# A change to a kernel

A Trainium2 kernel in Tile for eight cores. Each change is traced through the code before it is run; then its result is given, and at the end why.

## The kernel

This version passes the check below. Lines that stand in the diff are not repeated here, as marked.

~~~python
# ... lines 1 to 3 stand in the diff
from concourse import mybir
BF = mybir.dt.bfloat16
F32 = mybir.dt.float32
# ... lines 7 to 19 stand in the diff
        "L0_ffn_W_gate": (all8, None),
        "L0_ffn_W_down": (all8, None),
    }
def _hadamard(n):
    h = np.ones((1, 1), np.float32)
    while h.shape[0] < n:
# ... lines 26 to 32 stand in the diff
    sel = np.zeros((128, 4, 128), np.float32)
    for r in range(8):
# ... lines 35 to 368 stand in the diff
~~~

## The check

Each version is built for the chip and then run in the instruction-level simulator with its race detector on. The run must end, and the outputs must be finite and agree with the reference within bounds. A version can fail by a data race, a semaphore race, a deadlock, NaN or inf, wrong values, a read of memory that it has not written, or a refusal by the build. The simulator fills memory that was never written with NaN and refuses most reads of bytes that still belong to an earlier tile. Tile gives a tile its slot at its first write; tiles of one tag take their slots in the order in which the code first writes them, while other ready work may be reordered; a deadlock over slots is found when the kernel is built.

## Change 1, to the kernel above

~~~diff
--- before.py
+++ after.py
@@ -1,3 +1,4 @@
+import contextlib
 import numpy as np
 import ml_dtypes
 import concourse.bass as bass
@@ -7,13 +8,13 @@
 ALU = mybir.AluOpType
 ACTF = mybir.ActivationFunctionType
 G8 = [list(range(8))]
-D = 128
 SCALE = 1.0 / float(np.sqrt(128.0))
 def input_shard_spec():
     all8 = ("core_a", "core_b", "hbm")
     grp = ("core_b", "hbm")
     return {
         "L0_attn_x": ("core_a", None, None),
+        "L0_c": ("core_a", None),
         "L0_attn_weight_qkv": (grp, None),
         "L0_attn_weight_proj": (None, grp),
         "L0_ffn_W_up": (all8, None),
@@ -26,7 +27,6 @@
         h = np.block([[h, h], [h, -h]])
     return h
 def _consts():
-    ident = np.eye(128, dtype=np.float32)
     had = _hadamard(128)
     k = np.arange(128)
     mask = np.where(k[None, :] >= k[:, None], 3.0e38, 0.0).astype(np.float32)
@@ -35,334 +35,434 @@
         for p in range(16):
             for blk in range(4):
                 sel[r * 16 + p, blk, (r // 4) * 64 + blk * 16 + p] = 1.0
-    return np.concatenate([ident, had, -had, mask, sel.reshape(128, 512)], axis=1).astype(ml_dtypes.bfloat16)
+    return np.concatenate([mask, had, -had, sel.reshape(128, 512)], axis=1).astype(ml_dtypes.bfloat16)
 def kernel(tc, ins, outs):
     nc = tc.nc
-    x = ins["L0_attn_x"]
     out = outs[0]
+    iddram = nc.inline_tensor(np.eye(128, dtype=np.float32).astype(ml_dtypes.bfloat16), name="kident")
     cdram = nc.inline_tensor(_consts(), name="kconsts")
-    import contextlib
-    es = contextlib.ExitStack()
-    with es:
+    with contextlib.ExitStack() as es:
         cp = es.enter_context(tc.tile_pool(name="const", bufs=1))
         wk = es.enter_context(tc.tile_pool(name="work", bufs=2))
         pp = es.enter_context(tc.tile_pool(name="pp", bufs=4))
-        psS = es.enter_context(tc.psum_pool(name="psS", bufs=2))
-        psO = es.enter_context(tc.psum_pool(name="psO", bufs=1))
+        psS = es.enter_context(tc.psum_pool(name="psS", bufs=3))
+        psO = es.enter_context(tc.psum_pool(name="psO", bufs=3))
         psM = es.enter_context(tc.psum_pool(name="psM", bufs=2))
-        def smallps(name="m"):
-            return psM.tile([128, 512], F32, name=name, tag="m")
+        es.enter_context(tc.manual_schedule())
+        def mps(name="m", dt=F32, w=512):
+            return psM.tile([128, w], dt, name=name, tag="m")
+        def sps(name="s", dt=F32, w=512):
+            return psS.tile([128, w], dt, name=name, tag="s")
+        def ops(name="o", dt=F32, w=258):
+            return psO.tile([128, w], dt, name=name, tag="o")
         xt = cp.tile([128, 8, 256], BF, name="xt")
-        xr = x[0].rearrange("(t p) f -> p t f", p=128)
-        for j in range(4):
-            nc.sync.dma_start(out=xt[:, 2 * j:2 * j + 2, :], in_=xr[:, 2 * j:2 * j + 2, :])
-        kc = cp.tile([128, 1024], BF, name="kc")
-        nc.scalar.dma_start(out=kc[:], in_=cdram[:, :])
-        ident = kc[:, 0:128]
+        xr = ins["L0_attn_x"][0].rearrange("(t p) f -> p t f", p=128)
+        cc2 = cp.tile([128, 2], BF, name="cc2")
+        ident = cp.tile([128, 128], BF, name="ident")
+        wm = cp.tile([128, 2, 1536], BF, name="wm")
+        wmr = ins["L0_wmod"].rearrange("(t p) f -> p t f", p=128)
+        wq = cp.tile([128, 6, 256], BF, name="wq")
+        kc = cp.tile([128, 896], BF, name="kc")
+        mask = kc[:, 0:128]
         had = kc[:, 128:256]
         nhad = kc[:, 256:384]
-        mask = kc[:, 384:512]
-        sel = kc[:, 512:1024].rearrange("p (b t) -> p b t", b=4)
-        wq = cp.tile([128, 6, 256], BF, name="wq")
-        nc.scalar.dma_start(out=wq[:], in_=ins["L0_attn_weight_qkv"].rearrange("(t p) f -> p t f", p=128))
-        wm = cp.tile([128, 2, 1536], BF, name="wm")
-        wmr = ins["L0_wmod"].rearrange("(t p) f -> p t f", p=128)
-        pid = nc.gpsimd.partition_id()
-        rows = cp.tile([24, 128], BF, name="rows")
-        cr = ins["L0_c"]
-        nc.gpsimd.dma_start(out=rows[0:4, :], in_=cr.rearrange("b (t f) -> (b t) f", f=128))
-        bsel = pid // 4
-        crr = cr.rearrange("b (t f) -> (b t) f", f=128)
-        nc.gpsimd.dma_start(out=rows[4:6, :], in_=crr[bass.ds(bsel * 2, 2), :])
-        nc.gpsimd.dma_start(out=wm[:, :, 0:512], in_=wmr[:, :, 0:512])
-        ws = ins["L0_ffn_Wscale_ug"].rearrange("(t f) -> t f", f=128)
-        nc.gpsimd.dma_start(out=rows[6:7, :], in_=ws[bass.ds(pid, 1), :])
-        nc.gpsimd.dma_start(out=rows[7:8, :], in_=ws[bass.ds(pid + 8, 1), :])
-        nc.sync.dma_start(out=rows[8:16, :], in_=ins["L0_ffn_SU_dp"].rearrange("(t f) -> t f", f=128))
-        nc.sync.dma_start(out=rows[16:18, :], in_=ins["L0_ffn_SU_ug"].rearrange("(t f) -> t f", f=128))
-        nc.sync.dma_start(out=rows[18:20, :], in_=ins["L0_ffn_Wscale_dp"].rearrange("(t f) -> t f", f=128))
-        nc.gpsimd.dma_start(out=wm[:, :, 512:1536], in_=wmr[:, :, 512:1536])
+        sel = kc[:, 384:896].rearrange("p (b t) -> p b t", b=4)
+        rows = cp.tile([14, 128], BF, name="rows")
         wug = cp.tile([128, 2, 256], BF, name="wug")
+        wdn = cp.tile([32, 1024], BF, name="wdn")
+        wp = cp.tile([128, 2, 512], BF, name="wp")
+        nc.sync.dma_start(out=xt[:, 0:2, :], in_=xr[:, 0:2, :])
+        nc.sync.dma_start(out=cc2[:], in_=ins["L0_c"][0].rearrange("(t p) -> p t", p=128))
+        nc.sync.dma_start(out=wm[:, :, 0:512], in_=wmr[:, :, 0:512])
+        nc.sync.dma_start(out=ident[:], in_=iddram[:, :])
+        nc.sync.dma_start(out=xt[:, 2:4, :], in_=xr[:, 2:4, :])
+        nc.sync.dma_start(out=wq[:], in_=ins["L0_attn_weight_qkv"].rearrange("(t p) f -> p t f", p=128))
+        nc.sync.dma_start(out=xt[:, 4:8, :], in_=xr[:, 4:8, :])
+        nc.sync.dma_start(out=kc[:], in_=cdram[:, :])
+        nc.sync.dma_start(out=wm[:, :, 512:1536], in_=wmr[:, :, 512:1536])
+        nc.sync.dma_start(out=rows[0:8, :], in_=ins["L0_ffn_SU_dp"].rearrange("(t f) -> t f", f=128))
+        nc.sync.dma_start(out=rows[8:10, :], in_=ins["L0_ffn_SU_ug"].rearrange("(t f) -> t f", f=128))
+        nc.sync.dma_start(out=rows[10:12, :], in_=ins["L0_ffn_Wscale_dp"].rearrange("(t f) -> t f", f=128))
+        pid = nc.sync.partition_id()
+        ws = ins["L0_ffn_Wscale_ug"].rearrange("(u t f) -> u t f", u=2, f=128)
+        nc.sync.dma_start(out=rows[12:14, :], in_=ws[:, bass.ds(pid, 1), :].rearrange("u t f -> (u t) f"))
+        nc.sync.dma_start(out=wp[:], in_=ins["L0_attn_weight_proj"].rearrange("(t p) f -> p t f", p=128))
         nc.sync.dma_start(out=wug[:, 0, :], in_=ins["L0_ffn_W_up"][:, :])
         nc.sync.dma_start(out=wug[:, 1, :], in_=ins["L0_ffn_W_gate"][:, :])
-        wdn = cp.tile([32, 1024], BF, name="wdn")
         nc.sync.dma_start(out=wdn[:], in_=ins["L0_ffn_W_down"][:, :])
-        wp = cp.tile([128, 2, 512], BF, name="wp")
-        nc.sync.dma_start(out=wp[:], in_=ins["L0_attn_weight_proj"].rearrange("(t p) f -> p t f", p=128))
-        nhalf = cp.tile([128, 8], F32, name="nhalf")
-        nc.gpsimd.memset(nhalf[:], -0.5)
-        ones = cp.tile([128, 128], BF, name="ones")
-        nc.vector.memset(ones[:], 1.0)
+        wrm = cp.tile([128, 512], BF, name="wrm")
+        nc.vector.memset(wrm[:], 0.0)
+        tl = cp.tile([128, 1], F32, name="tl")
+        nc.scalar.activation(tl[:], wrm[:, 0:1], ACTF.Tanh)
         vS = cp.tile([128, 8, 130], BF, name="vS")
         nc.vector.memset(vS[:, :, 128:130], 1.0)
-        ps = psM.tile([128, 512], BF, name="rt", tag="m")
-        nc.tensor.transpose(ps[:, 0:20], rows[0:20, :], kc[0:20, 0:20])
-        vec = cp.tile([128, 20], F32, name="vec")
-        nc.vector.tensor_copy(vec[:], ps[:, 0:20])
-        th = cp.tile([128, 6], F32, name="th")
-        nc.scalar.activation(th[:], vec[:, 0:6], ACTF.Tanh, scale=0.5)
-        sc1 = cp.tile([128, 6], F32, name="sc1")
-        nc.vector.scalar_tensor_tensor(sc1[:], th[:], 1.0, vec[:, 0:6], ALU.add, ALU.mult)
-        scT = cp.tile([128, 2, 3], BF, name="scT")
-        nc.vector.tensor_scalar(scT[:].rearrange("p t b -> p b t"), sc1[:].rearrange("p (b t) -> p b t", t=2), 0.5, None, ALU.mult)
-        scB = cp.tile([128, 2, 2, 64], BF, name="scB")
-        nc.gpsimd.tensor_copy(scB[:], scT[:, :, 0:2].unsqueeze(3).broadcast_to([128, 2, 2, 64]))
-        modT = cp.tile([128, 10, 3], F32, name="modT")
-        for part, blks in ((0, range(0, 4)), (1, range(4, 10))):
-            ps = smallps()
-            for n, o in enumerate(blks):
-                for t in range(2):
-                    nc.tensor.matmul(ps[:, 3 * n:3 * n + 3], lhsT=wm[:, t, o * 128:o * 128 + 128], rhs=scT[:, t, :], start=(t == 0), stop=(t == 1))
-            n = len(blks)
-            o0 = blks[0]
-            nc.vector.tensor_copy(modT[:, o0:o0 + n, :], ps[:, 0:3 * n].rearrange("p (o b) -> p o b", b=3))
-            if part == 0:
-                g1a = cp.tile([128, 2], F32, name="g1a")
-                nc.vector.tensor_scalar(g1a[:], modT[:, 2:4, 2], 1.0, None, ALU.add)
-        wqT = cp.tile([128, 2, 768], BF, name="wqT")
-        for t in range(2):
-            ps = psS.tile([128, 1024], BF, name="wt", tag="s")
-            for m in range(6):
-                nc.tensor.transpose(ps[:, m * 128:m * 128 + 128], wq[:, m, t * 128:t * 128 + 128], ident)
-            if t == 0:
-                nc.scalar.copy(wqT[:, t, :], ps[:, 0:768])
-            else:
-                nc.vector.tensor_copy(wqT[:, t, :], ps[:, 0:768])
+        def warm(n, w=512):
+            ps = mps("warm")
+            for _ in range(n):
+                nc.tensor.matmul(ps[:, 0:w], lhsT=wrm[:, 0:128], rhs=wrm[:, 0:w], start=True, stop=True)
+        warm(10)
         stats = cp.tile([128, 8, 6], F32, name="stats")
         mv = cp.tile([128, 8, 2], F32, name="mv")
         rstd = cp.tile([128, 8], F32, name="rstd")
         ve = cp.tile([128, 8], F32, name="ve")
+        nhalf = cp.tile([128, 8], F32, name="nhalf")
+        nc.gpsimd.memset(nhalf[:], -0.5)
+        nmr = cp.tile([128, 8], F32, name="nmr")
         xn = cp.tile([128, 8, 256], BF, name="xn")
         hT = cp.tile([128, 2, 1024], BF, name="hT")
         qT = cp.tile([128, 8, 4, 128], BF, name="qT")
         kT = cp.tile([128, 1024], BF, name="kT")
-        def ln_pair(j):
+        wqT = cp.tile([128, 2, 768], BF, name="wqT")
+        modT = cp.tile([128, 12], F32, name="modT")
+        g1a = cp.tile([128, 2], F32, name="g1a")
+        def ln_stats(j):
             for t in (2 * j, 2 * j + 1):
                 nc.vector.bn_stats(stats[:, t, :], xt[:, t, :])
+            for t in (2 * j, 2 * j + 1):
                 nc.vector.bn_aggr(mv[:, t, :], stats[:, t, :])
             s = slice(2 * j, 2 * j + 2)
             nc.vector.tensor_scalar(ve[:, s], mv[:, s, 1], 1e-5, None, ALU.add)
             nc.gpsimd.tensor_tensor(rstd[:, s], ve[:, s], nhalf[:, s], ALU.pow)
-            for t in (2 * j, 2 * j + 1):
-                nc.vector.tensor_scalar(xn[:, t, :], xt[:, t, :], mv[:, t, 0:1], rstd[:, t:t + 1], ALU.subtract, ALU.mult)
-            ps = psM.tile([128, 2, 256], BF, name="xT", tag="m")
-            for f in range(2):
-                for u in range(2):
-                    nc.tensor.transpose(ps[:, f, u * 128:u * 128 + 128], xn[:, 2 * j + u, f * 128:f * 128 + 128], ident)
-            for f in range(2):
-                dst = hT[:, f, j * 256:j * 256 + 256]
-                if f == 0:
-                    nc.scalar.activation(dst, ps[:, f, :], ACTF.Identity, scale=g1a[:, f:f + 1], bias=modT[:, f, 2:3])
-                else:
-                    nc.vector.tensor_scalar(dst, ps[:, f, :], g1a[:, f:f + 1], modT[:, f, 2:3], ALU.mult, ALU.add)
-        def qkv_half(hf):
+        def ln_norm(j):
+            t0, t1 = 2 * j, 2 * j + 1
+            nc.vector.scalar_tensor_tensor(nmr[:, t1:t1 + 1], mv[:, t1, 0:1], -1.0, rstd[:, t1:t1 + 1], ALU.mult, ALU.mult)
+            nc.scalar.activation(xn[:, t1, :], xt[:, t1, :], ACTF.Identity, scale=rstd[:, t1:t1 + 1], bias=nmr[:, t1:t1 + 1])
+            nc.vector.tensor_scalar(xn[:, t0, :], xt[:, t0, :], mv[:, t0, 0:1], rstd[:, t0:t0 + 1], ALU.subtract, ALU.mult)
+        def ln_transpose(j):
+            ps = mps("xT", BF)
+            for u in range(2):
+                for f in range(2):
+                    nc.tensor.transpose(ps[:, f * 256 + u * 128:f * 256 + u * 128 + 128], xn[:, 2 * j + u, f * 128:f * 128 + 128], ident[:])
+            nc.scalar.activation(hT[:, 0, j * 256:j * 256 + 256], ps[:, 0:256], ACTF.Identity, scale=g1a[:, 0:1], bias=modT[:, 0:1])
+            nc.vector.tensor_scalar(hT[:, 1, j * 256:j * 256 + 256], ps[:, 256:512], g1a[:, 1:2], modT[:, 1:2], ALU.mult, ALU.add)
+        def k_half(hf):
             tok = slice(hf * 512, hf * 512 + 512)
-            ps = psS.tile([128, 1024], F32, name="kv", tag="s")
+            ps = sps("k")
             for t in range(2):
-                nc.tensor.matmul(ps[:, 0:512], lhsT=wqT[:, t, 512:640], rhs=hT[:, t, tok], start=(t == 0), stop=(t == 1))
+                nc.tensor.matmul(ps[:], lhsT=wqT[:, t, 512:640], rhs=hT[:, t, tok], start=(t == 0), stop=(t == 1))
+            nc.vector.tensor_copy(kT[:, tok], ps[:])
+        def q_half(hf, h):
+            tok = slice(hf * 512, hf * 512 + 512)
+            ps = sps("q")
+            for t in range(2):
+                nc.tensor.matmul(ps[:], lhsT=wqT[:, t, h * 128:h * 128 + 128], rhs=hT[:, t, tok], start=(t == 0), stop=(t == 1))
+            dst = qT[:, 4 * hf:4 * hf + 4, h, :]
+            src = ps[:].rearrange("p (b q) -> p b q", b=4)
+            if h % 2 == 0:
+                nc.scalar.copy(dst, src)
+            else:
+                nc.vector.tensor_copy(dst, src)
+        def v_half(hf):
+            ps = sps("v")
             for m in range(4):
                 for t in range(2):
-                    nc.tensor.matmul(ps[:, 512 + m * 128:640 + m * 128], lhsT=hT[:, t, hf * 512 + m * 128:hf * 512 + m * 128 + 128], rhs=wqT[:, t, 640:768], start=(t == 0), stop=(t == 1))
-            nc.vector.tensor_copy(kT[:, tok], ps[:, 0:512])
-            nc.scalar.copy(vS[:, 4 * hf:4 * hf + 4, 0:128], ps[:, 512:1024].rearrange("p (m d) -> p m d", m=4))
-            for pr in range(2):
-                ps = psS.tile([128, 1024], F32, name="q", tag="s")
-                for h in range(2):
-                    for t in range(2):
-                        hh = 2 * pr + h
-                        nc.tensor.matmul(ps[:, h * 512:h * 512 + 512], lhsT=wqT[:, t, hh * 128:hh * 128 + 128], rhs=hT[:, t, tok], start=(t == 0), stop=(t == 1))
-                dst = qT[:, 4 * hf:4 * hf + 4, 2 * pr:2 * pr + 2, :].rearrange("p b h q -> p h b q")
-                src = ps[:].rearrange("p (h b q) -> p h b q", h=2, b=4)
-                if pr == 0:
-                    nc.scalar.copy(dst, src)
-                else:
-                    nc.vector.tensor_copy(dst, src)
-        for j in range(2):
-            ln_pair(j)
-        qkv_half(0)
-        for j in range(2, 4):
-            ln_pair(j)
-        qkv_half(1)
-        dg = cp.tile([128, 2, 128], BF, name="dg")
-        for u in range(2):
-            nc.vector.tensor_scalar(dg[:, u, :], ident, vec[:, 6 + u:7 + u], None, ALU.mult)
-        ps = smallps()
+                    nc.tensor.matmul(ps[:, m * 128:m * 128 + 128], lhsT=hT[:, t, hf * 512 + m * 128:hf * 512 + m * 128 + 128], rhs=wqT[:, t, 640:768], start=(t == 0), stop=(t == 1))
+            nc.scalar.copy(vS[:, 4 * hf:4 * hf + 4, 0:128], ps[:].rearrange("p (m d) -> p m d", m=4))
+        ln_stats(0)
+        ch = cp.tile([128, 2], F32, name="ch")
+        nc.vector.tensor_scalar(ch[:], cc2[:], 0.5, None, ALU.mult)
+        th = cp.tile([128, 2], F32, name="th")
+        nc.scalar.activation(th[:], cc2[:], ACTF.Tanh, scale=0.5)
+        scT = cp.tile([128, 2], BF, name="scT")
+        nc.vector.scalar_tensor_tensor(scT[:], th[:], 1.0, ch[:], ALU.add, ALU.mult)
+        ps = mps("mod1")
+        for o in range(4):
+            for t in range(2):
+                nc.tensor.matmul(ps[:, o:o + 1], lhsT=wm[:, t, o * 128:o * 128 + 128], rhs=scT[:, t:t + 1], start=(t == 0), stop=(t == 1))
+        ln_norm(0)
+        ln_stats(1)
+        nc.vector.tensor_scalar(g1a[:], ps[:, 2:4], 1.0, None, ALU.add)
+        nc.vector.tensor_copy(modT[:, 0:4], ps[:, 0:4])
+        ln_transpose(0)
+        ln_norm(1)
         for t in range(2):
-            for u in range(2):
-                nc.tensor.matmul(ps[:, t * 256 + u * 128:t * 256 + u * 128 + 128], lhsT=wug[:, u, t * 128:t * 128 + 128], rhs=dg[:, u, :], start=True, stop=True)
-        wt1 = cp.tile([128, 2, 256], BF, name="wt1")
-        nc.scalar.copy(wt1[:], ps[:].rearrange("p (t f) -> p t f", t=2))
-        pay = cp.tile([128, 768], BF, name="pay")
-        ps = smallps()
-        for a in range(2):
-            for t in range(2):
-                nc.tensor.matmul(ps[:, a * 256:a * 256 + 256], lhsT=(nhad if a == 1 and t == 1 else had), rhs=wt1[:, t, :], start=(t == 0), stop=(t == 1))
-        for a in range(2):
-            nc.vector.tensor_scalar(pay[:, a * 256:a * 256 + 256], ps[:, a * 256:a * 256 + 256], vec[:, 16 + a:17 + a], 1.0 / 16.0, ALU.mult, ALU.mult)
-        ps = psM.tile([128, 256], BF, name="wdt", tag="m")
-        for b in range(8):
-            nc.tensor.transpose(ps[:, b * 32:b * 32 + 32], wdn[:, b * 128:b * 128 + 128], kc[0:32, 0:32])
-        wd1 = cp.tile([128, 256], BF, name="wd1")
-        nc.scalar.copy(wd1[:], ps[:])
-        ps = smallps()
-        nc.tensor.matmul(ps[:, 0:256], lhsT=had, rhs=wd1[:], start=True, stop=True)
-        bt = [cp.tile([128, 8, 32], F32, name="bt%d" % s) for s in range(4)]
-        nc.scalar.mul(bt[0][:].rearrange("p b o -> p (b o)"), ps[:, 0:256], 1.0 / 64.0)
-        for s in range(3):
-            src = bt[s][:].rearrange("p (a c d) o -> p c a (d o)", c=2, d=1 << s)
-            dst = bt[s + 1][:].rearrange("p (a c d) o -> p c a (d o)", c=2, d=1 << s)
-            nc.vector.tensor_add(dst[:, 0], src[:, 0], src[:, 1])
-            nc.vector.tensor_sub(dst[:, 1], src[:, 0], src[:, 1])
-        nc.vector.tensor_tensor(pay[:, 512:768].rearrange("p (b o) -> p b o", b=8), bt[3][:], vec[:, 8:16].unsqueeze(2).broadcast_to([128, 8, 32]), ALU.mult)
-        wall = cp.tile([128, 8, 768], BF, name="wall")
-        with tc.collective(replica_groups=G8, shared_outs=[wall[:]], sems=1) as cc:
-            (recv,) = cc.sems
-            inc = cc.remote_dma_broadcast_einops(wall[:], pay[:], remote_sem=recv, repeat="R p f -> S p R f")
-            cc.wait_inc(recv, inc, acquire=[wall[:]])
+            ps = ops("wt", BF, 768)
+            for m in range(6):
+                nc.tensor.transpose(ps[:, m * 128:m * 128 + 128], wq[:, m, t * 128:t * 128 + 128], ident[:])
+            if t == 0:
+                nc.scalar.copy(wqT[:, t, :], ps[:])
+            else:
+                nc.vector.tensor_copy(wqT[:, t, :], ps[:])
+        ln_transpose(1)
+        ln_stats(2)
+        k_half(0)
+        q_half(0, 0)
+        q_half(0, 1)
+        ln_norm(2)
+        ln_stats(3)
+        q_half(0, 2)
+        q_half(0, 3)
+        ln_transpose(2)
+        ln_norm(3)
+        v_half(0)
+        vec = cp.tile([128, 14], F32, name="vec")
+        def t_vec():
+            ps = mps("vt", BF, 16)
+            nc.tensor.transpose(ps[:, 0:14], rows[:], ident[0:14, 0:14])
+            nc.vector.tensor_copy(vec[:], ps[:, 0:14])
         def clamp_gate(dst, src, tmp):
             nc.vector.tensor_scalar(tmp, src, 0.0, 2.0, ALU.is_ge, ALU.mult)
             nc.vector.tensor_scalar(tmp, tmp, -1.0, None, ALU.add)
             nc.vector.tensor_tensor(dst, src, tmp, ALU.mult)
             nc.vector.scalar_tensor_tensor(dst, dst, 0.25, tmp, ALU.max, ALU.mult)
-        ga = cp.tile([128, 2], F32, name="ga")
-        gt = cp.tile([128, 2], F32, name="gt")
-        clamp_gate(ga[:], modT[:, 4:6, 2], gt[:])
+        gate = cp.tile([128, 12], F32, name="gate")
+        gtmp = cp.tile([128, 12], F32, name="gtmp")
         dga = cp.tile([128, 2, 128], BF, name="dga")
-        for t in range(2):
-            nc.vector.tensor_scalar(dga[:, t, :], ident, ga[:, t:t + 1], None, ALU.mult)
+        pay = cp.tile([128, 784], BF, name="pay")
+        nc.vector.memset(pay[:, 780:784], 0.0)
+        def t_mod():
+            ps = mps("mod2")
+            for o in range(4, 12):
+                for t in range(2):
+                    nc.tensor.matmul(ps[:, o:o + 1], lhsT=wm[:, t, o * 128:o * 128 + 128], rhs=scT[:, t:t + 1], start=(t == 0), stop=(t == 1))
+            nc.vector.tensor_copy(modT[:, 4:12], ps[:, 4:12])
+            clamp_gate(gate[:, 4:12], modT[:, 4:12], gtmp[:, 4:12])
+            for t in range(2):
+                nc.vector.tensor_scalar(dga[:, t, :], ident[:], gate[:, 4 + t:5 + t], None, ALU.mult)
+        def t_payx():
+            gw = wk.tile([128, 6], F32, name="gw")
+            nc.vector.tensor_scalar(gw[:, 0:2], modT[:, 8:10], 1.0, None, ALU.add)
+            nc.vector.tensor_copy(gw[:, 2:4], modT[:, 6:8])
+            nc.vector.tensor_mul(gw[:, 4:6], gate[:, 10:12], vec[:, 10:12])
+            nc.vector.tensor_copy(pay[:, 768:774], gw[:])
+            nc.vector.tensor_tensor(pay[:, 774:780], gw[:], pay[:, 768:774], ALU.subtract)
         wpT = cp.tile([128, 4, 256], BF, name="wpT")
-        for pr in range(2):
-            ps = smallps()
+        def t_wp(pr):
+            ps = mps("wpt")
             for h in range(2):
                 for t in range(2):
                     nc.tensor.matmul(ps[:, h * 256 + t * 128:h * 256 + t * 128 + 128], lhsT=wp[:, t, (2 * pr + h) * 128:(2 * pr + h) * 128 + 128], rhs=dga[:, t, :], start=True, stop=True)
-            nc.scalar.copy(wpT[:, 2 * pr:2 * pr + 2, :], ps[:].rearrange("p (h f) -> p h f", h=2))
-        g1b = cp.tile([128, 2, 2], F32, name="g1b")
-        nc.vector.tensor_scalar(g1b[:], modT[:, 8:10, 0:2], 1.0, None, ALU.add)
-        dws = cp.tile([128, 2, 128], BF, name="dws")
-        for t in range(2):
-            nc.vector.tensor_scalar(dws[:, t, :], ident, vec[:, 18 + t:19 + t], None, ALU.mult)
-        ps = smallps()
-        for t in range(2):
-            nc.tensor.matmul(ps[:, 0:256], lhsT=scB[:, t].rearrange("p b q -> p (b q)"), rhs=wm[:, t, 1280:1536], start=(t == 0), stop=(t == 1))
-        for t in range(2):
-            nc.tensor.matmul(ps[:, 256 + t * 128:384 + t * 128], lhsT=ones[:], rhs=dws[:, t, :], start=True, stop=True)
-        gb0 = cp.tile([128, 512], F32, name="gb0")
-        nc.scalar.copy(gb0[:], ps[:])
+            nc.vector.tensor_copy(wpT[:, 2 * pr:2 * pr + 2, :], ps[:].rearrange("p (h f) -> p h f", h=2))
+        dg = cp.tile([128, 2, 128], BF, name="dg")
+        wt1 = cp.tile([128, 2, 256], BF, name="wt1")
+        wd1 = cp.tile([128, 256], BF, name="wd1")
+        bt = [cp.tile([128, 8, 32], F32, name="bt%d" % s) for s in range(4)]
+        wall = cp.tile([128, 8, 784], BF, name="wall")
+        def t_dg():
+            for u in range(2):
+                nc.vector.tensor_scalar(dg[:, u, :], ident[:], vec[:, 12 + u:13 + u], None, ALU.mult)
+        def t_wt1():
+            ps = mps("wt1p")
+            for t in range(2):
+                for u in range(2):
+                    nc.tensor.matmul(ps[:, t * 256 + u * 128:t * 256 + u * 128 + 128], lhsT=wug[:, u, t * 128:t * 128 + 128], rhs=dg[:, u, :], start=True, stop=True)
+            nc.vector.tensor_copy(wt1[:], ps[:].rearrange("p (t f) -> p t f", t=2))
+        def t_wdt():
+            ps = mps("wdt", BF, 256)
+            for b in range(8):
+                nc.tensor.transpose(ps[:, b * 32:b * 32 + 32], wdn[:, b * 128:b * 128 + 128], ident[0:32, 0:32])
+            nc.vector.tensor_copy(wd1[:], ps[:])
+        def t_wh():
+            ps = mps("wh")
+            for a in range(2):
+                for t in range(2):
+                    nc.tensor.matmul(ps[:, a * 256:a * 256 + 256], lhsT=(nhad if a == 1 and t == 1 else had), rhs=wt1[:, t, :], start=(t == 0), stop=(t == 1))
+            for a in range(2):
+                nc.vector.tensor_scalar(pay[:, a * 256:a * 256 + 256], ps[:, a * 256:a * 256 + 256], vec[:, 8 + a:9 + a], 1.0 / 16.0, ALU.mult, ALU.mult)
+        def t_wdh():
+            ps = mps("wdh", F32, 256)
+            nc.tensor.matmul(ps[:], lhsT=had, rhs=wd1[:], start=True, stop=True)
+            nc.vector.tensor_scalar(bt[0][:].rearrange("p b o -> p (b o)"), ps[:], 1.0 / 64.0, None, ALU.mult)
+            for s in range(3):
+                src = bt[s][:].rearrange("p (a c d) o -> p c a (d o)", c=2, d=1 << s)
+                dst = bt[s + 1][:].rearrange("p (a c d) o -> p c a (d o)", c=2, d=1 << s)
+                nc.gpsimd.tensor_tensor(dst[:, 0], src[:, 0], src[:, 1], ALU.add)
+                nc.gpsimd.tensor_tensor(dst[:, 1], src[:, 0], src[:, 1], ALU.subtract)
+            nc.gpsimd.tensor_tensor(pay[:, 512:768].rearrange("p (b o) -> p b o", b=8), bt[3][:], vec[:, 0:8].unsqueeze(2).broadcast_to([128, 8, 32]), ALU.mult)
+        def exch(dst, src, **pat):
+            with tc.collective(replica_groups=G8, shared_outs=[dst], sems=1) as cc:
+                (recv,) = cc.sems
+                inc = cc.remote_dma_broadcast_einops(dst, src, remote_sem=recv, **pat)
+                cc.wait_inc(recv, inc, acquire=[dst])
+        def t_wgather():
+            exch(wall[:], pay[:], repeat="R p f -> S p R f")
         GB = cp.tile([128, 256], F32, name="GB")
-        gbt = cp.tile([128, 256], F32, name="gbt")
-        clamp_gate(GB[:], gb0[:, 0:256], gbt[:])
-        nc.vector.tensor_mul(GB[:], GB[:], gb0[:, 256:512])
-        lsum = cp.tile([128, 8, 4], F32, name="lsum")
-        def attn_block(i, part, slot):
-            o = psO.tile([128, 2, 512], F32, name="o", tag="o")
-            n = i + 1
-            pairs = [(k, min(k + 2, n)) for k in range(0, n, 2)]
-            for k0, k1 in pairs:
-                s = psS.tile([128, 1024], F32, name="s", tag="s")
-                for k in range(k0, k1):
-                    nc.tensor.matmul(s[:, (k - k0) * 512:(k - k0) * 512 + 512], lhsT=kT[:, k * 128:k * 128 + 128], rhs=qT[:, i].rearrange("p h q -> p (h q)"), start=True, stop=True)
-                w = (k1 - k0) * 512
-                p = pp.tile([128, 1024], BF, name="p", tag="p")
-                nc.scalar.activation(p[:, 0:w], s[:, 0:w], ACTF.Exp, scale=SCALE)
-                if k1 == n:
-                    dsl = p[:, w - 512:w].rearrange("p (h q) -> p h q", h=4)
-                    nc.vector.tensor_tensor(dsl, dsl, mask.unsqueeze(1).broadcast_to([128, 4, 128]), ALU.min)
-                for k in range(k0, k1):
-                    for h in range(4):
-                        nc.tensor.matmul(o[:, h // 2, (h % 2) * 129:(h % 2) * 129 + 129], lhsT=p[:, (k - k0) * 512 + h * 128:(k - k0) * 512 + h * 128 + 128], rhs=vS[:, k, 0:129], start=(k == 0 and h % 2 == 0), stop=(k == n - 1 and h % 2 == 1), skip_group_check=True)
-            ov = o[:, :, 0:258].rearrange("p j (h d) -> p j h d", h=2)
-            nc.vector.tensor_copy(lsum[:, i].rearrange("p (j h) -> p j h", j=2), ov[:, :, :, 128])
-            rl = wk.tile([128, 4], F32, name="rl", tag="rl")
-            nc.vector.reciprocal(rl[:], lsum[:, i])
-            on = wk.tile([128, 4, 128], BF, name="on", tag="on")
-            for j in range(2):
-                nc.vector.tensor_tensor(on[:, 2 * j:2 * j + 2, :], ov[:, j, :, 0:128], rl[:, 2 * j:2 * j + 2].unsqueeze(2).broadcast_to([128, 2, 128]), ALU.mult)
-            pt = psM.tile([128, 4, 128], BF, name="oT", tag="m")
+        gcol = cp.tile([128, 2, 4, 64], BF, name="gcol")
+        mx = cp.tile([128, 2, 4], F32, name="mx")
+        def t_gcol():
+            nc.vector.tensor_tensor(mx[:], wall[:, 0:8:4, 768:772], wall[:, 0:8:4, 774:778], ALU.add)
+            for b in range(2):
+                for hl in range(2):
+                    nc.gpsimd.tensor_copy(gcol[:, b, 2 * hl:2 * hl + 2], wall[:, 4 * b, 772 + 6 * hl:774 + 6 * hl].unsqueeze(2).broadcast_to([128, 2, 64]))
+        def t_GB():
+            ps = mps("gb", F32, 256)
+            for b in range(2):
+                for t in range(2):
+                    for hl in range(2):
+                        nc.tensor.matmul(ps[64 * b:64 * b + 64, t * 128:t * 128 + 128], lhsT=gcol[:, b, 2 * hl + t, :], rhs=ident[:], start=(hl == 0), stop=(hl == 1))
+            nc.scalar.copy(GB[:], ps[:])
+        rl = cp.tile([128, 8, 4], F32, name="rl")
+        part = [cp.tile([128, 4, 256], BF, name="part%d" % c) for c in range(2)]
+        rec = [cp.tile([128, 1024], BF, name="rec%d" % c) for c in range(2)]
+        order = [3, 0, 1, 2, 4, 5, 6, 7]
+        units = []
+        for i in order:
+            ks = [i] + list(range(i))
+            for n, k in enumerate(ks):
+                units.append((i, k, n == 0, n == len(ks) - 1))
+        P = {}
+        O = {}
+        def emit_qk(u):
+            i, k, first, last = units[u]
+            s = sps()
+            nc.tensor.matmul(s[:], lhsT=kT[:, k * 128:k * 128 + 128], rhs=qT[:, i].rearrange("p h q -> p (h q)"), start=True, stop=True)
+            p = pp.tile([128, 4, 128], BF, name="p", tag="p")
+            nc.scalar.activation(p[:].rearrange("p h q -> p (h q)"), s[:], ACTF.Exp, scale=SCALE)
+            if k == i:
+                nc.vector.tensor_tensor(p[:], p[:], mask.unsqueeze(1).broadcast_to([128, 4, 128]), ALU.min)
+            P[u] = p
+        def emit_pv(u):
+            i, k, first, last = units[u]
+            if first:
+                O[i] = [ops(), ops()]
+            p = P.pop(u)
             for h in range(4):
-                nc.tensor.transpose(pt[:, h, :], on[:, h, :], ident)
+                o = O[i][h // 2]
+                nc.tensor.matmul(o[:, (h % 2) * 129:(h % 2) * 129 + 129], lhsT=p[:, h, :], rhs=vS[:, k, 0:129], start=(first and h % 2 == 0), stop=(last and h % 2 == 1), skip_group_check=True)
+            if last:
+                on = wk.tile([128, 4, 128], BF, name="on", tag="on")
+                for j in range(2):
+                    ov = O[i][j][:].rearrange("p (h d) -> p h d", h=2)
+                    nc.vector.reciprocal(rl[:, i, 2 * j:2 * j + 2], ov[:, :, 128])
+                    nc.vector.tensor_tensor(on[:, 2 * j:2 * j + 2, :], ov[:, :, 0:128], rl[:, i, 2 * j:2 * j + 2].unsqueeze(2).broadcast_to([128, 2, 128]), ALU.mult)
+                return on
+        def emit_tr(i, on):
+            pt = mps("oT", BF)
+            for h in range(4):
+                nc.tensor.transpose(pt[:, h * 128:h * 128 + 128], on[:, h, :], ident[:])
             ot = wk.tile([128, 4, 128], BF, name="ot", tag="ot")
-            nc.vector.tensor_copy(ot[:], pt[:])
-            pj = smallps("pj")
+            nc.scalar.copy(ot[:].rearrange("p h q -> p (h q)"), pt[:])
+            return ot
+        def emit_proj(i, ot):
+            pj = mps("pj", F32, 256)
             for h in range(4):
-                nc.tensor.matmul(pj[:, 0:256], lhsT=ot[:, h, :], rhs=wpT[:, h, :], start=(h == 0), stop=(h == 3))
-            nc.vector.scalar_tensor_tensor(part[:, slot, :], xt[:, i, :], 0.25, pj[:, 0:256], ALU.mult, ALU.add)
-        def exchange(part, recvt):
-            with tc.collective(replica_groups=G8, shared_outs=[recvt[:]], sems=1) as cc:
-                (recv,) = cc.sems
-                inc = cc.remote_dma_broadcast_einops(recvt[:], part[:].rearrange("p b f -> p (b f)"), remote_sem=recv, rearrange="R (S p) f -> S (R p) f")
-                cc.wait_inc(recv, inc, acquire=[recvt[:]])
-        def ffn(recvt, c):
-            px = smallps("x1")
-            rv = recvt[:].rearrange("p (b f) -> p b f", b=4)
-            for b in range(4):
-                nc.tensor.matmul(px[:, 0:256], lhsT=sel[:, b, :], rhs=rv[:, b, :], start=(b == 0), stop=(b == 3))
-            x1 = wk.tile([128, 256], F32, name="x1", tag="x1")
-            nc.scalar.copy(x1[:], px[:, 0:256])
-            st = wk.tile([128, 6], F32, name="st", tag="st")
-            m2 = wk.tile([128, 2], F32, name="m2", tag="m2")
-            nc.vector.bn_stats(st[:], px[:, 0:256])
-            nc.vector.bn_aggr(m2[:], st[:])
-            v2 = wk.tile([128, 2], F32, name="v2", tag="v2")
-            nc.vector.tensor_scalar(v2[:, 0:1], m2[:, 1:2], 1e-5, None, ALU.add)
-            nc.gpsimd.tensor_tensor(v2[:, 1:2], v2[:, 0:1], nhalf[:, 0:1], ALU.pow)
-            xn2 = wk.tile([128, 256], BF, name="xn2", tag="xn2")
-            nc.vector.tensor_scalar(xn2[:], px[:, 0:256], m2[:, 0:1], v2[:, 1:2], ALU.subtract, ALU.mult)
-            pt = psM.tile([128, 2, 128], BF, name="x2T", tag="m")
-            for t in range(2):
-                nc.tensor.transpose(pt[:, t, :], xn2[:, t * 128:t * 128 + 128], ident)
-            h2 = wk.tile([128, 2, 128], BF, name="h2", tag="h2")
-            for t in range(2):
-                for b in range(2):
-                    nc.vector.tensor_scalar(h2[:, t, b * 64:b * 64 + 64], pt[:, t, b * 64:b * 64 + 64], g1b[:, t, b:b + 1], modT[:, 6 + t, b:b + 1], ALU.mult, ALU.add)
-            gT = wk.tile([128, 8, 128], BF, name="gT", tag="gT")
-            for hf in range(2):
-                pg = smallps("pg")
-                pu = smallps("pu")
-                for r in range(4):
-                    R = hf * 4 + r
-                    for t in range(2):
-                        nc.tensor.matmul(pg[:, r * 128:r * 128 + 128], lhsT=wall[:, R, t * 256 + 128:t * 256 + 256], rhs=h2[:, t, :], start=(t == 0), stop=(t == 1))
-                for r in range(4):
-                    R = hf * 4 + r
-                    for t in range(2):
-                        nc.tensor.matmul(pu[:, r * 128:r * 128 + 128], lhsT=wall[:, R, t * 256:t * 256 + 128], rhs=h2[:, t, :], start=(t == 0), stop=(t == 1))
+                nc.tensor.matmul(pj[:], lhsT=ot[:, h, :], rhs=wpT[:, h, :], start=(h == 0), stop=(h == 3))
+            nc.vector.scalar_tensor_tensor(part[i // 4][:, i % 4, :], xt[:, i, :], 0.25, pj[:], ALU.mult, ALU.add)
+        class Ffn:
+            def __init__(self, c):
+                self.c = c
+            def sel(self):
+                px = mps("x1", F32, 256)
+                rv = rec[self.c][:].rearrange("p (b f) -> p b f", b=4)
+                for b in range(4):
+                    nc.tensor.matmul(px[:], lhsT=sel[:, b, :], rhs=rv[:, b, :], start=(b == 0), stop=(b == 3))
+                st = wk.tile([128, 6], F32, name="st", tag="st")
+                m2 = wk.tile([128, 4], F32, name="m2", tag="m2")
+                nc.vector.bn_stats(st[:], px[:])
+                nc.vector.bn_aggr(m2[:, 0:2], st[:])
+                nc.vector.tensor_scalar(m2[:, 3:4], m2[:, 1:2], 1e-5, None, ALU.add)
+                nc.gpsimd.tensor_tensor(m2[:, 2:3], m2[:, 3:4], nhalf[:, 0:1], ALU.pow)
+                self.x1 = wk.tile([128, 256], F32, name="x1", tag="x1")
+                nc.scalar.copy(self.x1[:], px[:])
+                self.xn2 = wk.tile([128, 256], BF, name="xn2", tag="xn2")
+                nc.vector.tensor_scalar(self.xn2[:], self.x1[:], m2[:, 0:1], m2[:, 2:3], ALU.subtract, ALU.mult)
+            def tr(self):
+                pt = mps("x2T", BF, 256)
+                for t in range(2):
+                    nc.tensor.transpose(pt[:, t * 128:t * 128 + 128], self.xn2[:, t * 128:t * 128 + 128], ident[:])
+                self.h2 = wk.tile([128, 2, 128], BF, name="h2", tag="h2")
+                for t in range(2):
+                    for b in range(2):
+                        wx = mx[:, b, :]
+                        src = pt[:, t * 128 + b * 64:t * 128 + b * 64 + 64]
+                        dst = self.h2[:, t, b * 64:b * 64 + 64]
+                        if t == 0:
+                            nc.scalar.activation(dst, src, ACTF.Identity, scale=wx[:, t:t + 1], bias=wx[:, 2 + t:3 + t])
+                        else:
+                            nc.vector.tensor_scalar(dst, src, wx[:, t:t + 1], wx[:, 2 + t:3 + t], ALU.mult, ALU.add)
+                self.gT = wk.tile([128, 8, 128], BF, name="gT", tag="gT")
+            def ug(self, hf):
+                pg = sps("pg")
+                pu = sps("pu")
+                for dst, off in ((pg, 128), (pu, 0)):
+                    for r in range(4):
+                        R = hf * 4 + r
+                        for t in range(2):
+                            nc.tensor.matmul(dst[:, r * 128:r * 128 + 128], lhsT=wall[:, R, t * 256 + off:t * 256 + off + 128], rhs=self.h2[:, t, :], start=(t == 0), stop=(t == 1))
                 tg = wk.tile([128, 512], F32, name="tg", tag="tg")
                 nc.scalar.activation(tg[:], pg[:], ACTF.Tanh, scale=0.5)
                 sg = wk.tile([128, 512], F32, name="sg", tag="sg")
                 nc.vector.scalar_tensor_tensor(sg[:], tg[:], 1.0, pg[:], ALU.add, ALU.mult)
-                nc.vector.tensor_tensor(gT[:, hf * 4:hf * 4 + 4, :].rearrange("p r q -> p (r q)"), sg[:], pu[:], ALU.mult)
-            py = smallps("py")
-            for k in range(8):
-                nc.tensor.matmul(py[:, 0:256].rearrange("p (r o) -> p r o", r=8), lhsT=gT[:, k, :], rhs=wall[:, :, 512 + k * 32:544 + k * 32], start=(k == 0), stop=(k == 7))
-            y1 = wk.tile([128, 256], F32, name="y1", tag="y1")
-            nc.vector.tensor_tensor(y1[:], py[:, 0:256], GB[:], ALU.mult)
-            yo = wk.tile([128, 256], BF, name="yo", tag="yo")
-            nc.vector.tensor_tensor(yo[:], y1[:], x1[:], ALU.add)
-            return yo
-        def gather_out(yo, c):
-            ev = cp.tile([128, 8, 256], BF, name="ev%d" % c)
-            with tc.collective(replica_groups=G8, shared_outs=[ev[:]], sems=1) as cc:
-                (recv,) = cc.sems
-                inc = cc.remote_dma_broadcast_einops(ev[:], yo[:], remote_sem=recv, repeat="R p f -> S p R f")
-                cc.wait_inc(recv, inc, acquire=[ev[:]])
-            for b in range(2):
-                for blk in range(4):
-                    t0 = (4 * (1 - c) + blk) * 128
-                    dst = out[b, t0:t0 + 128, :].rearrange("(r p) f -> p r f", r=8)
-                    eng = nc.sync if blk % 2 == 0 else nc.scalar
-                    eng.dma_start(out=dst, in_=ev[b * 64 + blk * 16:b * 64 + blk * 16 + 16])
-        partA = cp.tile([128, 4, 256], BF, name="partA")
-        partB = cp.tile([128, 4, 256], BF, name="partB")
-        recA = cp.tile([128, 1024], BF, name="recA")
-        recB = cp.tile([128, 1024], BF, name="recB")
-        for i in range(4, 8):
-            attn_block(i, partA, i - 4)
-        exchange(partA, recA)
-        for i in range(0, 4):
-            attn_block(i, partB, i)
-        exchange(partB, recB)
-        yA = ffn(recA, 0)
-        gather_out(yA, 0)
-        yB = ffn(recB, 1)
-        gather_out(yB, 1)
+                nc.vector.tensor_tensor(self.gT[:, hf * 4:hf * 4 + 4, :].rearrange("p r q -> p (r q)"), sg[:], pu[:], ALU.mult)
+            def down(self):
+                py = mps("py", F32, 256)
+                for k in range(8):
+                    nc.tensor.matmul(py[:].rearrange("p (r o) -> p r o", r=8), lhsT=self.gT[:, k, :], rhs=wall[:, :, 512 + k * 32:544 + k * 32], start=(k == 0), stop=(k == 7))
+                y1 = wk.tile([128, 256], F32, name="y1", tag="y1")
+                nc.vector.tensor_tensor(y1[:], py[:], GB[:], ALU.mult)
+                self.yo = wk.tile([128, 256], BF, name="yo", tag="yo")
+                nc.vector.tensor_tensor(self.yo[:], y1[:], self.x1[:], ALU.add)
+            def gather(self):
+                c = self.c
+                ev = cp.tile([128, 8, 256], BF, name="ev%d" % c)
+                exch(ev[:], self.yo[:], repeat="R p f -> S p R f")
+                for b in range(2):
+                    dst = out[b, c * 512:c * 512 + 512, :].rearrange("(q r) f -> q r f", r=8)
+                    eng = nc.sync if b == 0 else nc.scalar
+                    eng.dma_start(out=dst, in_=ev[b * 64:b * 64 + 64])
+        fa, fb = Ffn(0), Ffn(1)
+        nu = len(units)
+        todo = {u: [] for u in range(nu + 12)}
+        def at(u, f):
+            todo[u].append(f)
+        at(0, lambda: ln_transpose(3))
+        at(0, t_vec)
+        at(1, lambda: k_half(1))
+        at(1, t_mod)
+        at(2, lambda: q_half(1, 0))
+        at(3, lambda: q_half(1, 1))
+        at(3, lambda: t_wp(0))
+        at(4, lambda: t_wp(1))
+        at(4, lambda: q_half(1, 2))
+        at(5, lambda: q_half(1, 3))
+        at(6, lambda: v_half(1))
+        at(7, t_dg)
+        at(9, t_wt1)
+        at(10, t_wdt)
+        at(12, t_wh)
+        at(13, t_wdh)
+        at(13, t_payx)
+        UA = 9 + 5
+        at(UA + 2, t_wgather)
+        at(26, fa.sel)
+        at(29, t_gcol)
+        at(31, t_GB)
+        at(33, fa.tr)
+        emit_qk(0)
+        emit_qk(1)
+        for u in range(nu):
+            if u + 2 < nu:
+                emit_qk(u + 2)
+            on = emit_pv(u)
+            if on is not None:
+                i = units[u][0]
+                cell = {}
+                def f_tr(i=i, on=on, cell=cell):
+                    cell["ot"] = emit_tr(i, on)
+                def f_pj(i=i, cell=cell):
+                    emit_proj(i, cell["ot"])
+                if u < nu - 1:
+                    at(u + 3, f_tr)
+                    at(u + 5, f_pj)
+                    if u == 9:
+                        at(u + 5, lambda: exch(rec[0][:], part[0][:].rearrange("p b f -> p (b f)"), rearrange="R (p S) f -> S (R p) f"))
+                else:
+                    last = (f_tr, f_pj)
+            for f in todo[u]:
+                f()
+        for u in range(nu, nu + 12):
+            for f in todo[u]:
+                f()
+        fa.ug(0)
+        last[0]()
+        fa.ug(1)
+        last[1]()
+        exch(rec[1][:], part[1][:].rearrange("p b f -> p (b f)"), rearrange="R (p S) f -> S (R p) f")
+        fa.down()
+        fb.sel()
+        fa.gather()
+        fb.tr()
+        fb.ug(0)
+        fb.ug(1)
+        fb.down()
+        fb.gather()
~~~

### Trace

1. Hunks in order.
 - Imports: `contextlib` moves to the top and `D` goes. `L0_c` becomes sharded on `core_a`.
 - `_consts`: identity goes to its own `kident`; `kc` is now mask, had, -had, sel, 896 wide.
 - Pools: psS 3, psO 3, psM 2, with tags s, o, m; `manual_schedule()` entered.
 - Loads: all on sync; `cc2`, and `rows` at 14 rows.
 - LN, modulation and QKV are split into helpers.
 - Payload grows to 784 columns, carrying modulation columns; `gcol`, `GB` and `mx` come from `wall`.
 - Attention becomes a unit pipeline with `todo` lists.
 - Exchange uses `(p S)`; FFN becomes a class; the output store is reshaped.

2. PSUM room. The largest m and s tiles are 512 F32, 2048 bytes, one bank. The o tag holds 258 F32 (1032 bytes) or 768 BF (1536 bytes), one bank. 3+3+2 = 8 banks, exactly the eight the Trainium skill gives on its PSUM page. It fits.

3. Constants. `mask = kc[:, 0:128]`, had at 128, -had at 256, sel at 384:896. The concatenation is `[mask, had, -had, sel]`: 128*3+512 = 896. Slices match.

4. `rows`: 0:8 SU_dp, 8:10 SU_ug, 10:12 Wscale_dp, 12:14 Wscale_ug. All 14 rows are written before the transpose with `ident[0:14, 0:14]`. Readers: `vec[:, 8 + a]` (SU_ug), `vec[:, 12 + u]` (ug scale), `vec[:, 10:12]`, `vec[:, 0:8]`: each on its own rows. The ug load, `ws[:, bass.ds(pid, 1), :]`, gives flat rows pid and 8+pid, as the old two loads did. Grouping `(u t)` with t of size 1 keeps one stride of 1024 elements. Legal on what is printed.

5. Does a moved DMA cast? The skill allows a cast only from GpSimd. `wm`, `L0_c` and Wscale_ug move to sync. The sibling Wscale_dp and all the other weights already went through sync into BF tiles, but the dtype of `L0_c` and `L0_wmod` is not printed. Nothing printed shows a cast.

6. Modulation. `L0_c` per core is one row; `cc2` is [128, 2]; `scT` = (tanh(c/2)+1)*c/2, the silu. In mod1 each column o opens with start at t=0 and closes at t=1. The next start clears bits only, not data, so finished columns survive. `modT[:, 0:4]` and `g1a` are read from `ps` before `ln_transpose(0)`. The warm tile is written and never read; that leaves no reader to wait for.

7. Payload: 768:774 hold bf16 of (1+scale2, shift2, gate2*Wscale), 774:780 the remainder, 780:784 zeros. Nothing is unwritten. `mx` adds 768:772 to 774:778 of ranks 0 and 4, one per batch: scale in 0:2, shift in 2:4, as `wx[:, t]` and `wx[:, 2 + t]` read. `gcol` takes 772:774 and 778:780. In `t_GB`, `gcol` [128, 64] against ident gives g[j] on partitions 64b..64b+63; hl 0 starts, hl 1 adds. Output starts 0 and 64 are legal column tiles.

8. Token mapping. `"R (p S) f -> S (R p) f"` sends token p*8+S to core S, landing at partition R*16+p. `sel` maps it to (R//4)*64+blk*16+p. The store views tokens as `(q r)`, r=8, with q = blk*16+p and r = source core: token blk*128+p*8+S. Consistent. `part[0]` holds i = 0..3 and goes to `out[b, 0:512]`, which is c*512 for c=0.

9. Units: block 3 is u0-3, block 0 u4, block 1 u5-6, block 2 u7-9, block 4 u10-14, then 15-20, 21-27, 28-35; nu = 36. Operands: `qk(10)` is emitted at u=8, after `k_half(1)` at 1 and `q_half(1,3)` at 5. `pv(10)` follows `v_half(1)` at 6. `wpT` is written at 3 and 4; the first projection is at 8. The exchange at 14 is appended after the projection of block 2, also at 14; blocks 3, 0 and 1 project at 8, 9 and 11. All four slots of `part[0]` are written.

10. p tiles: when `qk(u+2)` is emitted, u and u+1 are still live: three of four slots. Accumulators: block 3 takes o slots 0 and 1, block 0 takes 2 and 0; the vector reads of block 3 precede. Only h even on the first unit starts; h odd finds cleared bits and overwrites its columns 129:258. The diagonal is now first, with `first` following position, not k==0. Correct.

11. Can the `on` tag, two slots, block? on(3) is written at u=3, on(0) at u=4, on(1) in `emit_pv(6)`. The reader of on(3), `f_tr` at u+3 = 6, runs from `todo[6]` after `emit_pv(6)`. So in code order the third write precedes the transpose that frees its slot. On the engines: Vector stops at on(1). TensorE goes on through `v_half(1)` and then the transpose of on(3). `v_half(1)` needs an s slot; the earlier s readers are exps and q copies emitted before on(1). The transpose needs an m slot; its predecessors `t_wp(0)` and `t_wp(1)` were copied by Vector earlier. Nothing on TensorE before that transpose needs Vector work after on(1). So no cycle exists per engine. A scheduler taking one strict global order would stop here; how `manual_schedule` treats this is not printed, and other ready work may pass a waiting first write.

12. Later trips: on(2) at u=9 needs the transpose of on(0) at 7; on(4) at 14 needs that of block 1 at 9; on(7) at 35 needs that of block 5 at 23. `ot`: block 1 at 9 needs the projection of block 3 at 8. All are ahead in code.

13. FFN: `fa.sel` at 26 after the exchange at 14; `t_gcol` at 29, `t_GB` at 31, `fa.tr` at 33 after the gather at 16. `ug` takes two of three s slots per half; the readers follow at once. `x1`, `xn2`, `h2` and `gT` have two slots for two instances. Each gather has its own `ev`. All cores issue collectives in the same order, and each sends before it waits.

14. GpSimd's new operands are SBUF only: `bt`, `vec`, `pay`, `wall`, `gcol`, pow on `m2`. Two-engine reads of one PSUM bank (`xT`, `x2T`) are ordered by Tile's bank tracking.

15. Weighing: values, layouts and first writes agree. The riskiest new access is on(1) at u=6, closed by the transpose of on(3) being reachable on TensorE without later Vector work. What remains open is how the builder orders slots under `manual_schedule`, and the strided forms. The forecast is a pass, with a slot deadlock as the leading alternative.

Verdict before the run: it passes the check (chance of passing: 69 in 100).

### Result

The version passed the check.

## Why change 1 passed

A near version read memory that it had not written, or went out of bounds:

~~~text
concourse.bass_interp.WorkerFailure: Worker process crashed during simulation: 2 (exit code 1), 3 (exit code 1), 5 (exit code 1), 6 (exit code 1), 8 (exit code 1)
Worker 2 raised RuntimeError: Attempt to read data for sbuf tensor pay_298 (id: 39) accessed memory that's partially uninitialized
(The other workers' errors are in this exception's `raised`, and on stderr.)
~~~

From that version to this one:

~~~diff
--- before.py
+++ after.py
@@ -210,5 +210,5 @@
         dga = cp.tile([128, 2, 128], BF, name="dga")
         pay = cp.tile([128, 784], BF, name="pay")
-        payx = pay[:, 768:776].bitcast(F32)
+        nc.vector.memset(pay[:, 780:784], 0.0)
         def t_mod():
             ps = mps("mod2")
@@ -221,10 +221,10 @@
                 nc.vector.tensor_scalar(dga[:, t, :], ident[:], gate[:, 4 + t:5 + t], None, ALU.mult)
         def t_payx():
-            nc.vector.tensor_scalar(payx[:, 0:2], modT[:, 8:10], 1.0, None, ALU.add)
-            nc.vector.tensor_copy(payx[:, 2:4], modT[:, 6:8])
-            gw = wk.tile([128, 2], F32, name="gw")
-            nc.vector.tensor_mul(gw[:], gate[:, 10:12], vec[:, 10:12])
-            nc.vector.tensor_copy(pay[:, 776:778], gw[:])
-            nc.vector.tensor_tensor(pay[:, 778:780], gw[:], pay[:, 776:778], ALU.subtract)
+            gw = wk.tile([128, 6], F32, name="gw")
+            nc.vector.tensor_scalar(gw[:, 0:2], modT[:, 8:10], 1.0, None, ALU.add)
+            nc.vector.tensor_copy(gw[:, 2:4], modT[:, 6:8])
+            nc.vector.tensor_mul(gw[:, 4:6], gate[:, 10:12], vec[:, 10:12])
+            nc.vector.tensor_copy(pay[:, 768:774], gw[:])
+            nc.vector.tensor_tensor(pay[:, 774:780], gw[:], pay[:, 768:774], ALU.subtract)
         wpT = cp.tile([128, 4, 256], BF, name="wpT")
         def t_wp(pr):
@@ -279,7 +279,10 @@
         GB = cp.tile([128, 256], F32, name="GB")
         gcol = cp.tile([128, 2, 4, 64], BF, name="gcol")
+        mx = cp.tile([128, 2, 4], F32, name="mx")
         def t_gcol():
+            nc.vector.tensor_tensor(mx[:], wall[:, 0:8:4, 768:772], wall[:, 0:8:4, 774:778], ALU.add)
             for b in range(2):
-                nc.gpsimd.tensor_copy(gcol[:, b], wall[:, 4 * b, 776:780].unsqueeze(2).broadcast_to([128, 4, 64]))
+                for hl in range(2):
+                    nc.gpsimd.tensor_copy(gcol[:, b, 2 * hl:2 * hl + 2], wall[:, 4 * b, 772 + 6 * hl:774 + 6 * hl].unsqueeze(2).broadcast_to([128, 2, 64]))
         def t_GB():
             ps = mps("gb", F32, 256)
@@ -361,5 +364,5 @@
                 for t in range(2):
                     for b in range(2):
-                        wx = wall[:, 4 * b, 768:776].bitcast(F32)
+                        wx = mx[:, b, :]
                         src = pt[:, t * 128 + b * 64:t * 128 + b * 64 + 64]
                         dst = self.h2[:, t, b * 64:b * 64 + 64]
~~~

The weight gather sends the whole payload: `exch(wall[:], pay[:], repeat="R p f -> S p R f")` reads all 784 columns of `pay`, so every column needs a writer first, even one that no core uses.

In the passing version `t_wh` writes 0:512, `t_wdh` 512:768, and `t_payx` 768:774 and 774:780. That leaves four columns, filled by `nc.vector.memset(pay[:, 780:784], 0.0)`. The producers run at units 12 and 13 and the gather at 16.

The near version had the same 784-column tile. Its `payx = pay[:, 768:776].bitcast(F32)` is four F32 values, all written; `pay[:, 776:778]` and `pay[:, 778:780]` were written too. Only 780:784 had no writer. The message names `pay_298` and says "partially uninitialized". That the gather's send is the refused read is likely: the message names no instruction, but the send is the access printed that covers those columns. The F32 view left no hole, so of the two changes to `pay`, the memset cures the message.

The deciding rule is the checker's refusal to read unwritten bytes, stated with the check and in the message. Whether the pad would harm a chip was not run.

The trace in hindsight. The forecast was right. Step 7 decided it: it accounts for 768:774, 774:780 and 780:784 and says "Nothing is unwritten". The trace's closing step names `on(1)` as the riskiest access instead, so the pad was covered without being weighed.

One clause of step 5 is false. It says that all the other weights already went through sync, but the version before loads `wq` with `nc.scalar.dma_start(out=wq[:]`, so `wq` moved too. The Scalar queue generates its descriptors in hardware as sync does and could not cast either, so the step's conclusion stands. The unit numbers, transposes at 6, 7, 9 and 23, projections at 8, 9, 11 and 14, and the eight banks recount as stated.

Step 5 rested on input dtypes not printed, step 11 on how `manual_schedule` orders a first write, and step 10's slot numbers on the allocator; two `wt` tiles take the o tag first. The pass settles that the build accepts the DMAs and finds no slot deadlock.

To carry over. When a payload tile is padded beyond its useful columns and then sent whole, add up the column ranges its writers cover and compare the sum with the full width that the send reads.
